# A change to a kernel

A Trainium2 kernel in Tile for eight cores. Each change is traced through the code before it is run; then its result is given, and at the end why.

## The inputs

From the reference program:

~~~python
kernel_name = 'mk_adaln_d1_jaxref_r4_ba4b26'
~~~

The reference program's inputs, by name, type and shape, before any split over the cores:

~~~text
L0_attn_inputs: bfloat16 [8, 1024, 256]
L0_attn_w_in: bfloat16 [768, 256]
L0_attn_w_out: bfloat16 [256, 256]
L0_attn_b_out: bfloat16 [256]
L0_ffn_W_r: bfloat16 [256, 256]
L0_ffn_W_k: bfloat16 [256, 256]
L0_ffn_W_v: bfloat16 [256, 256]
L0_ffn_mu_r: bfloat16 [256]
L0_ffn_mu_k: bfloat16 [256]
L0_c: bfloat16 [8, 256]
L0_wmod: bfloat16 [256, 1536]
~~~

## The kernel

This version passes the check below.

~~~python
import concourse.bass as bass
import concourse.tile as tile
from concourse import mybir
from concourse.libnrt import ArmIdentity, get_dma_mask_from_physical, logical_to_physical_core_id
BF = mybir.dt.bfloat16
F32 = mybir.dt.float32
ALU = mybir.AluOpType
ACT = mybir.ActivationFunctionType
AX = ("core_a", "core_b", "hbm")
NB = 8
H, HD = 16, 16
EPS = 1e-5
def input_shard_spec():
    return {"L0_attn_inputs": (AX, None, None), "L0_c": (AX, None)}
def _target(arm):
    base = arm.logical - arm.logical % 8
    phys = logical_to_physical_core_id(base)
    return phys, ArmIdentity(phys, n=128).pa
def kernel(tc, ins, outs):
    nc = tc.nc
    x_d, w_in_d, w_out_d, b_out_d = (ins[k] for k in ("L0_attn_inputs", "L0_attn_w_in", "L0_attn_w_out", "L0_attn_b_out"))
    wr_d, wk_d, wv_d = ins["L0_ffn_W_r"], ins["L0_ffn_W_k"], ins["L0_ffn_W_v"]
    mur_d, muk_d, c_d, wmod_d = ins["L0_ffn_mu_r"], ins["L0_ffn_mu_k"], ins["L0_c"], ins["L0_wmod"]
    out_d = outs[0]
    RING = 2
    LAG = 4
    import contextlib
    with contextlib.ExitStack() as st:
        cst = st.enter_context(tc.sbuf_pool(name="cst", bufs=1))
        wk = st.enter_context(tc.sbuf_pool(name="wk", bufs=3))
        pp = st.enter_context(tc.sbuf_pool(name="pp", bufs=LAG + 3))
        ps_s = st.enter_context(tc.psum_pool(name="ps_s", bufs=RING))
        ps_a = st.enter_context(tc.psum_pool(name="ps_a", bufs=1))
        ps_m = st.enter_context(tc.psum_pool(name="ps_m", bufs=7 - 2 * RING))
        st.enter_context(tc.manual_schedule())
        xs = cst.tile([128, NB, 256], BF, name="xs")
        xv = x_d[0, :, :].rearrange("(b p) d -> p b d", p=128)
        win = cst.tile([128, 6, 256], BF, name="win")
        wiv = w_in_d[:, :].rearrange("(k p) d -> p k d", p=128)
        wmod = cst.tile([128, 2, 1536], BF, name="wmod")
        wmv = wmod_d[:, :].rearrange("(k p) e -> p k e", p=128)
        ccol = cst.tile([128, 2], BF, name="ccol")
        bcol = cst.tile([128, 2], BF, name="bcol")
        mur = cst.tile([128, 2], BF, name="mur")
        muk = cst.tile([128, 2], BF, name="muk")
        wout = cst.tile([128, 2, 256], BF, name="wout")
        wr = cst.tile([128, 2, 256], BF, name="wr")
        wkk = cst.tile([128, 2, 256], BF, name="wkk")
        wv = cst.tile([128, 2, 256], BF, name="wv")
        nc.sync.dma_start(out=ccol[:], in_=c_d[0, :].rearrange("(k p) -> p k", p=128))
        nc.sync.dma_start(out=xs[:, 0:2, :], in_=xv[:, 0:2, :])
        nc.scalar.dma_start(out=win[:, 0:4, :], in_=wiv[:, 0:4, :])
        nc.sync.dma_start(out=wmod[:, :, 0:512], in_=wmv[:, :, 0:512])
        nc.scalar.dma_start(out=win[:, 4:6, :], in_=wiv[:, 4:6, :])
        nc.sync.dma_start(out=xs[:, 2:4, :], in_=xv[:, 2:4, :])
        nc.sync.dma_start(out=wmod[:, :, 512:1536], in_=wmv[:, :, 512:1536])
        for t, d in ((bcol, b_out_d), (mur, mur_d), (muk, muk_d)):
            nc.sync.dma_start(out=t[:], in_=d[:].rearrange("(k p) -> p k", p=128))
        for t, d in ((wout, w_out_d), (wr, wr_d), (wkk, wk_d), (wv, wv_d)):
            nc.sync.dma_start(out=t[:], in_=d[:, :].rearrange("(k p) d -> p k d", p=128))
        nc.sync.dma_start(out=xs[:, 4:8, :], in_=xv[:, 4:8, :])
        onesb = cst.tile([128, 512], BF, name="onesb")
        nc.vector.memset(onesb[:], 1.0)
        ident = cst.tile([128, 128], BF, name="ident")
        nc.gpsimd.affine_select(out=ident[:], in_=onesb[:, 0:128], compare_op=ALU.is_equal, fill=0.0, base=0,
                                pattern=[[-1, 128]], channel_multiplier=1)
        neghalf = cst.tile([128, 4], F32, name="neghalf")
        nc.gpsimd.memset(neghalf[:], -0.5)
        hm4 = cst.tile([128, 4, 2], F32, name="hm4")
        nc.gpsimd.memset(hm4[:], 0.25)
        nc.gpsimd.affine_select(out=hm4[:], in_=hm4[:], compare_op=ALU.is_ge, fill=0.0, base=0,
                                pattern=[[-16, 4], [-64, 2]], channel_multiplier=1)
        nc.gpsimd.affine_select(out=hm4[:], in_=hm4[:], compare_op=ALU.is_ge, fill=0.0, base=15,
                                pattern=[[16, 4], [64, 2]], channel_multiplier=-1)
        hm = cst.tile([128, 4], F32, name="hm")
        nc.vector.tensor_reduce(out=hm[:], in_=hm4[:], op=ALU.max, axis=mybir.AxisListType.X)
        KT = cst.tile([128, 2, 1024], BF, name="KT")
        QM = cst.tile([128, NB, 2, 4, 128], BF, name="QM")
        V = cst.tile([128, NB, H, HD + 1], BF, name="V")
        h2T = cst.tile([128, 2, 1026], BF, name="h2T")
        xb = cst.tile([128, NB, 256], BF, name="xb")
        y = cst.tile([128, NB, 256], BF, name="y")
        rec = cst.tile([128, NB, H], F32, name="rec")
        recv = cst.tile([128, 8, NB, 256], BF, name="recv")
        wu = ps_s.tile([128, 512], F32, name="wu", tag="S")
        for _ in range(9):
            nc.tensor.matmul(wu[:], lhsT=onesb[:, 0:128], rhs=onesb[:], start=True, stop=True)
        th = cst.tile([128, 2], F32, name="th")
        nc.scalar.activation(out=th[:], in_=ccol[:], func=ACT.Tanh, scale=0.5)
        ch = cst.tile([128, 2], F32, name="ch")
        nc.vector.tensor_scalar(out=ch[:], in0=ccol[:], scalar1=0.5, scalar2=None, op0=ALU.mult)
        silf = cst.tile([128, 2], F32, name="silf")
        nc.vector.scalar_tensor_tensor(out=silf[:], in0=th[:], scalar=1.0, in1=ch[:], op0=ALU.add, op1=ALU.mult)
        sil = cst.tile([128, 2, 2], BF, name="sil")
        nc.vector.tensor_copy(out=sil[:, :, 0], in_=silf[:])
        nc.vector.tensor_tensor(out=sil[:, :, 1], in0=silf[:], in1=sil[:, :, 0], op=ALU.subtract)
        def mod_cols(lo, hi):
            pm = ps_m.tile([128, hi - lo], F32, name="pmod", tag="m")
            for m in range(lo, hi):
                for k in range(2):
                    for s in range(2):
                        nc.tensor.matmul(pm[:, m - lo:m - lo + 1], lhsT=wmod[:, k, m * 128:(m + 1) * 128],
                                         rhs=sil[:, k, s:s + 1], start=(k + s == 0), stop=(k + s == 2))
            return pm
        modT = cst.tile([128, 12], F32, name="modT")
        winT = cst.tile([128, 2, 768], BF, name="winT")
        def ln_stats(src, name):
            st6 = wk.tile([128, 6], F32, name=name + "st", tag=name + "st")
            nc.vector.bn_stats(out=st6[:], in_=src)
            mv = wk.tile([128, 2], F32, name=name + "mv", tag=name + "mv")
            nc.vector.bn_aggr(out=mv[:], in_=st6[:])
            ve = wk.tile([128, 1], F32, name=name + "ve", tag=name + "ve")
            nc.vector.tensor_scalar(out=ve[:], in0=mv[:, 1:2], scalar1=EPS, scalar2=None, op0=ALU.add)
            rs = wk.tile([128, 1], F32, name=name + "rs", tag=name + "rs")
            nc.gpsimd.tensor_tensor(out=rs[:], in0=ve[:], in1=neghalf[:, 0:1], op=ALU.pow)
            return mv, rs
        def ln_apply(src, mv, rs, name):
            xn = wk.tile([128, 256], BF, name=name + "xn", tag=name + "xn")
            nc.vector.tensor_scalar(out=xn[:], in0=src, scalar1=mv[:, 0:1], scalar2=rs[:], op0=ALU.subtract, op1=ALU.mult)
            return xn
        def to_T(xn, dst, sc, bi, name):
            pt = ps_m.tile([128, 2, 128], BF, name=name, tag="m")
            for k in range(2):
                nc.tensor.transpose(pt[:, k, :], xn[:, k * 128:(k + 1) * 128], ident[:])
            for k in range(2):
                nc.vector.tensor_scalar(out=dst(k), in0=pt[:, k, :], scalar1=sc[:, k:k + 1], scalar2=bi[:, k:k + 1],
                                        op0=ALU.mult, op1=ALU.add)
        def prep(i, stats=None):
            if stats is None:
                stats = ln_stats(xs[:, i, :], "l1")
                yield 3
            xn = ln_apply(xs[:, i, :], *stats, "l1")
            yield
            hT = wk.tile([128, 2, 128], BF, name="hT", tag="hT")
            to_T(xn, lambda k: hT[:, k, :], modT[:, 2:4], modT[:, 0:2], "phT")
            yield
            pk = ps_m.tile([128, 2, 2, 128], F32, name="pqk", tag="m")
            for s in range(2):
                for g in range(2):
                    for k in range(2):
                        nc.tensor.matmul(pk[:, s, g, :], lhsT=winT[:, k, s * 256 + g * 128:s * 256 + (g + 1) * 128], rhs=hT[:, k, :],
                                         start=(k == 0), stop=(k == 1))
            qT = wk.tile([128, 2, 128], BF, name="qT", tag="qT")
            nc.vector.tensor_copy(out=qT[:], in_=pk[:, 0, :, :])
            nc.vector.tensor_copy(out=KT[:, :, i * 128:(i + 1) * 128], in_=pk[:, 1, :, :])
            for e in range(4):
                nc.vector.tensor_scalar(out=QM[:, i, :, e, :], in0=qT[:], scalar1=hm[:, e:e + 1], scalar2=None, op0=ALU.mult)
            yield
            pv = ps_m.tile([128, 256], F32, name="pv", tag="m")
            for k in range(2):
                nc.tensor.matmul(pv[:], lhsT=hT[:, k, :], rhs=winT[:, k, 512:768], start=(k == 0), stop=(k == 1))
            nc.vector.tensor_copy(out=V[:, i, :, 0:HD], in_=pv[:].rearrange("p (h d) -> p h d", h=H))
            yield
        W = {}
        gates = cst.tile([128, 4], F32, name="gates")
        mus = cst.tile([128, 8], F32, name="mus")
        bbc = cst.tile([128, 256], BF, name="bbc")
        def weights2():
            pm = mod_cols(4, 12)
            nc.vector.tensor_copy(out=modT[:, 4:12], in_=pm[:])
            yield
            nc.vector.tensor_scalar(out=modT[:, 8:10], in0=modT[:, 8:10], scalar1=1.0, scalar2=None, op0=ALU.add)
            sgs, abs_ = [], []
            for o, m, f in ((0, 4, 1.0), (2, 10, 0.5)):
                sg = cst.tile([128, 2], F32, name=f"sg{o}")
                nc.vector.tensor_scalar(out=sg[:], in0=modT[:, m:m + 2], scalar1=0.0, scalar2=2.0 * f, op0=ALU.is_ge, op1=ALU.mult)
                ab = cst.tile([128, 2], F32, name=f"ab{o}")
                nc.vector.tensor_scalar(out=ab[:], in0=modT[:, m:m + 2], scalar1=-1.0, scalar2=0.25, op0=ALU.mult, op1=ALU.max)
                sgs.append(sg), abs_.append(ab)
            for o, m, f in ((0, 4, 1.0), (2, 10, 0.5)):
                nc.vector.tensor_tensor(out=abs_[o // 2][:], in0=modT[:, m:m + 2], in1=abs_[o // 2][:], op=ALU.max)
            for o, m in ((0, mur), (4, muk)):
                nc.vector.tensor_copy(out=mus[:, o:o + 2], in_=m[:])
                nc.vector.tensor_scalar(out=mus[:, o + 2:o + 4], in0=m[:], scalar1=-1.0, scalar2=1.0, op0=ALU.mult, op1=ALU.add)
            for o, m, f in ((0, 4, 1.0), (2, 10, 0.5)):
                nc.vector.scalar_tensor_tensor(out=gates[:, o:o + 2], in0=sgs[o // 2][:], scalar=-f, in1=abs_[o // 2][:], op0=ALU.add, op1=ALU.mult)
            yield
            bg = cst.tile([128, 2], F32, name="bg")
            nc.vector.tensor_tensor(out=bg[:], in0=bcol[:], in1=gates[:, 0:2], op=ALU.mult)
            bls = []
            for k in range(2):
                bl = cst.tile([128, 128], BF, name=f"bl{k}")
                nc.vector.tensor_scalar(out=bl[:], in0=onesb[:, 0:128], scalar1=bg[:, k:k + 1], scalar2=None, op0=ALU.mult)
                bls.append(bl)
            yield
            pb = ps_m.tile([128, 256], F32, name="pb", tag="m")
            for k in range(2):
                nc.tensor.matmul(pb[:, k * 128:(k + 1) * 128], lhsT=bls[k][:], rhs=ident[:], start=True, stop=True)
            nc.vector.tensor_copy(out=bbc[:], in_=pb[:])
            yield
            def tr(src, name):
                pt = ps_m.tile([128, 2, 256], BF, name=name, tag="m")
                for k in range(2):
                    for e in range(2):
                        nc.tensor.transpose(pt[:, k, e * 128:(e + 1) * 128], src[:, e, k * 128:(k + 1) * 128], ident[:])
                return pt
            for src, o, name in ((wout, 0, "woT"), (wv, 2, "wvT")):
                g = cst.tile([128, 2, 256], BF, name=name + "g")
                for e in range(2):
                    nc.vector.tensor_scalar(out=g[:, e, :], in0=src[:, e, :], scalar1=gates[:, o + e:o + e + 1], scalar2=None, op0=ALU.mult)
                yield
                pt = tr(g, name + "p")
                t = cst.tile([128, 2, 256], BF, name=name)
                nc.vector.tensor_copy(out=t[:], in_=pt[:])
                W[name] = t
                yield
            for src, o, name in ((wkk, 4, "wkT"), (wr, 0, "wrT")):
                pt = tr(src, name + "p")
                W[name] = [cst.tile([128, 2, 256], BF, name=f"{name}{s}") for s in range(2)]
                for s in range(2):
                    for k in range(2):
                        nc.vector.tensor_scalar(out=W[name][s][:, k, :], in0=pt[:, k, :], scalar1=mus[:, o + 2 * s + k:o + 2 * s + k + 1], scalar2=None, op0=ALU.mult)
                yield
        A = {}
        def normalise(i, acc):
            nc.vector.reciprocal(out=rec[:, i, :], in_=acc[:, :, HD])
            A[i] = cst.tile([128, H, HD], BF, name=f"A{i}")
            nc.vector.tensor_tensor(out=A[i][:], in0=acc[:, :, 0:HD], in1=rec[:, i, :].unsqueeze(2).to_broadcast([128, H, HD]), op=ALU.mult)
        def post(i):
            pt = ps_m.tile([128, 2, 128], BF, name="paT", tag="m")
            Af = A[i][:].rearrange("p h d -> p (h d)")
            for k in range(2):
                nc.tensor.transpose(pt[:, k, :], Af[:, k * 128:(k + 1) * 128], ident[:])
            aT = wk.tile([128, 2, 128], BF, name="aT", tag="aT")
            nc.vector.tensor_copy(out=aT[:], in_=pt[:])
            nc.gpsimd.tensor_tensor(out=xb[:, i, :], in0=xs[:, i, :], in1=bbc[:], op=ALU.add)
            yield
            po = ps_m.tile([128, 256], F32, name="po", tag="m")
            for k in range(2):
                nc.tensor.matmul(po[:], lhsT=aT[:, k, :], rhs=W["woT"][:, k, :], start=(k == 0), stop=(k == 1))
            x1 = wk.tile([128, 256], BF, name="x1", tag="x1")
            nc.vector.tensor_tensor(out=x1[:], in0=po[:], in1=xb[:, i, :], op=ALU.add)
            stats = ln_stats(x1[:], "l2")
            yield 3
            xn = ln_apply(x1[:], *stats, "l2")
            yield
            o = 2 + i * 128
            to_T(xn, lambda k: h2T[:, k, o:o + 128], modT[:, 8:10], modT[:, 6:8], "ph2T")
            yield
            pk = ps_m.tile([128, 2, 128], F32, name="pfk", tag="m")
            for d in range(2):
                n = 0
                for s in range(2):
                    for k in range(2):
                        nc.tensor.matmul(pk[:, d, :], lhsT=W["wkT"][s][:, k, d * 128:(d + 1) * 128], rhs=h2T[:, k, o - s:o - s + 128], start=(n == 0), stop=(n == 3))
                        n += 1
            kr = wk.tile([128, 2, 128], BF, name="kr", tag="kr")
            nc.vector.tensor_scalar(out=kr[:], in0=pk[:], scalar1=0.0, scalar2=None, op0=ALU.max)
            k2 = wk.tile([128, 2, 128], BF, name="k2", tag="k2")
            nc.vector.tensor_tensor(out=k2[:], in0=kr[:], in1=kr[:], op=ALU.mult)
            yield
            pr = ps_m.tile([128, 256], F32, name="pfr", tag="m")
            n = 0
            for s in range(2):
                for k in range(2):
                    nc.tensor.matmul(pr[:], lhsT=h2T[:, k, o - s:o - s + 128], rhs=W["wrT"][s][:, k, :], start=(n == 0), stop=(n == 3))
                    n += 1
            t = wk.tile([128, 256], BF, name="t", tag="t")
            nc.scalar.activation(out=t[:], in_=pr[:], func=ACT.Tanh, scale=0.5)
            yield
            pv = ps_m.tile([128, 256], F32, name="pfv", tag="m")
            for d in range(2):
                nc.tensor.matmul(pv[:], lhsT=k2[:, d, :], rhs=W["wvT"][:, d, :], start=(d == 0), stop=(d == 1))
            u = wk.tile([128, 256], BF, name="u", tag="u")
            nc.vector.scalar_tensor_tensor(out=u[:], in0=t[:], scalar=1.0, in1=pv[:], op0=ALU.add, op1=ALU.mult)
            nc.vector.tensor_tensor(out=y[:, i, :], in0=x1[:], in1=u[:], op=ALU.add)
            yield
        ov = out_d[:, :, :].rearrange("r (b p) d -> p r b d", p=128)
        with tc.collective(replica_groups=[list(range(8))], shared_outs=[recv[:]], sems=NB) as cc:
            def send(i):
                for arm in tc.SwitchCoreId([mybir.EngineType.Pool, mybir.EngineType.SP], n=128):
                    phys, pa = _target(arm)
                    r = arm.logical % 8
                    if r:
                        cc.remote_dma(recv[:, r, i, :], y[:, i, :], remote_sem=cc.sems[i], pid=pa.pnc, routing_id=pa.rid,
                                      dma_engine_mask=get_dma_mask_from_physical(int(arm), phys))
                    else:
                        if i == 0:
                            cc.wait_entry_barrier(synchronizes=[recv[:]])
                        tot = 0
                        for q in range(int(arm) // 8 * 8, int(arm) // 8 * 8 + 8):
                            if q != int(arm):
                                tot += bin(get_dma_mask_from_physical(q, int(arm))).count("1")
                        cc.wait_inc(cc.sems[i], tot, acquire=[recv[:, 1:8, i, :]])
                        nc.sync.dma_start(out=ov[:, 0, i, :], in_=y[:, i, :])
                        nc.sync.dma_start(out=ov[:, 1:8, i, :], in_=recv[:, 1:8, i, :])
            units = [(i, j, g) for i in range(NB) for j in [i] + list(range(i)) for g in range(2)]
            N = len(units)
            first_of = {i: min(n for n, x in enumerate(units) if x[0] == i) for i in range(NB)}
            last_of = {i: max(n for n, x in enumerate(units) if x[0] == i) for i in range(NB)}
            acc = {}
            pend = {}
            def scores(n):
                i, j, g = units[n]
                S = ps_s.tile([128, 2, 4, 128], F32, name="S", tag="S")
                for t in range(2):
                    b = 64 * t
                    nc.tensor.matmul(S[:, t], lhsT=KT[b:b + 64, g, j * 128:(j + 1) * 128], rhs=QM[b:b + 64, i, g],
                                     start=True, stop=True, tile_position=(b, 0))
                P = pp.tile([128, 8, 128], BF, name="P", tag="P")
                nc.scalar.activation(out=P[:], in_=S[:].rearrange("p t e q -> p (t e) q"), func=ACT.Exp)
                if j == i:
                    nc.gpsimd.affine_select(out=P[:], in_=P[:], compare_op=ALU.is_ge, fill=0.0, base=0,
                                            pattern=[[0, 8], [1, 128]], channel_multiplier=-1)
                pend[n] = P
            def values(n):
                i, j, g = units[n]
                P = pend.pop(n)
                if n == first_of[i]:
                    acc[i] = ps_a.tile([128, H, HD + 1], F32, name="acc", tag="acc")
                for e in range(8):
                    h = g * 8 + e
                    nc.tensor.matmul(acc[i][:, h, :], lhsT=P[:, e, :], rhs=V[:, j, h, :],
                                     start=(n == first_of[i] and e == 0), stop=(n == last_of[i] and e == 7), skip_group_check=True)
                if n == last_of[i]:
                    normalise(i, acc.pop(i))
            st0 = ln_stats(xs[:, 0, :], "l1")
            st1 = ln_stats(xs[:, 1, :], "l1")
            nc.gpsimd.memset(V[:, :, :, HD:HD + 1], 1.0)
            nc.gpsimd.memset(h2T[:, :, 0:2], 0.0)
            pT = [ps_s.tile([128, 4, 256], BF, name="pwT", tag="S") for k in range(1)]
            for e in range(4):
                for k in range(2):
                    nc.tensor.transpose(pT[0][:, e, k * 128:(k + 1) * 128], win[:, e, k * 128:(k + 1) * 128], ident[:])
            pm = mod_cols(0, 4)
            nc.vector.tensor_copy(out=modT[:, 0:2], in_=pm[:, 0:2])
            nc.vector.tensor_scalar(out=modT[:, 2:4], in0=pm[:, 2:4], scalar1=1.0, scalar2=None, op0=ALU.add)
            nc.scalar.activation(out=winT[:, :, 0:512].rearrange("p k (e f) -> p e k f", e=4),
                                 in_=pT[0][:].rearrange("p e (k f) -> p e k f", k=2), func=ACT.Copy)
            pT2 = ps_s.tile([128, 2, 256], BF, name="pwT2", tag="S")
            for e in range(2):
                for k in range(2):
                    nc.tensor.transpose(pT2[:, e, k * 128:(k + 1) * 128], win[:, 4 + e, k * 128:(k + 1) * 128], ident[:])
            nc.scalar.activation(out=winT[:, :, 512:768].rearrange("p k (e f) -> p e k f", e=2),
                                 in_=pT2[:].rearrange("p e (k f) -> p e k f", k=2), func=ACT.Copy)
            for _ in prep(0, st0):
                pass
            class Side:
                def __init__(self, name, gen, at):
                    self.name, self.gen, self.at = name, gen, at
            side = []
            done = set()
            sends = []
            def advance(x, now, gap):
                try:
                    w = next(x.gen)
                    x.at = now + max(gap, w or 0) if gap > 1 else now + 1
                except StopIteration:
                    side.remove(x)
                    done.add(x.name)
                    if x.name[0] == "o":
                        sends.append((now + 3, int(x.name[1:])))
            def step(now, rate, gap=2):
                ran = 0
                for x in list(side):
                    if ran < rate and x.at <= now:
                        advance(x, now, gap)
                        ran += 1
            def flush_sends(now):
                for x in list(sends):
                    if x[0] <= now:
                        send(x[1])
                        sends.remove(x)
            preps = [1, 2, 3, 4, 5, 6, 7]
            start_at = {1: 0, 2: 0, 3: 3, 4: 8, 5: 16, 6: 28, 7: 42}
            for i in range(1, NB):
                side.append(Side(f"p{i}", prep(i, st1 if i == 1 else None), start_at[i]))
            side.insert(2, Side("w", weights2(), 1))
            n = 0
            while n < N + LAG:
                if n < N:
                    i = units[n][0]
                    while i and f"p{i}" not in done:
                        advance([x for x in side if x.name == f"p{i}"][0], n, 1)
                    scores(n)
                if n >= LAG:
                    m = n - LAG
                    values(m)
                    if m == last_of[units[m][0]]:
                        side.append(Side(f"o{units[m][0]}", post(units[m][0]), n + 1))
                step(n, 2, 2 if n > 6 else 1)
                flush_sends(n)
                n += 1
            while side or sends:
                step(n, 3, 1)
                flush_sends(n)
                n += 1
~~~

## The check

Each version is built for the chip and then run in the instruction-level simulator with its race detector on. The run must end, and the outputs must be finite and agree with the reference within bounds. A version can fail by a data race, a semaphore race, a deadlock, NaN or inf, wrong values, a read of memory that it has not written, or a refusal by the build. The simulator fills memory that was never written with NaN and refuses most reads of bytes that still belong to an earlier tile. Tile gives a tile its slot at its first write; tiles of one tag take their slots in the order in which the code first writes them, while other ready work may be reordered; a deadlock over slots is found when the kernel is built.

## Change 1, to the kernel above

~~~diff
--- before.py
+++ after.py
@@ -47,11 +47,11 @@
         wr = cst.tile([128, 2, 256], BF, name="wr")
         wkk = cst.tile([128, 2, 256], BF, name="wkk")
         wv = cst.tile([128, 2, 256], BF, name="wv")
-        nc.sync.dma_start(out=ccol[:], in_=c_d[0, :].rearrange("(k p) -> p k", p=128))
         nc.sync.dma_start(out=xs[:, 0:2, :], in_=xv[:, 0:2, :])
-        nc.scalar.dma_start(out=win[:, 0:4, :], in_=wiv[:, 0:4, :])
+        nc.scalar.dma_start(out=ccol[:], in_=c_d[0, :].rearrange("(k p) -> p k", p=128))
+        nc.sync.dma_start(out=win[:, 0:4, :], in_=wiv[:, 0:4, :])
         nc.sync.dma_start(out=wmod[:, :, 0:512], in_=wmv[:, :, 0:512])
-        nc.scalar.dma_start(out=win[:, 4:6, :], in_=wiv[:, 4:6, :])
+        nc.sync.dma_start(out=win[:, 4:6, :], in_=wiv[:, 4:6, :])
         nc.sync.dma_start(out=xs[:, 2:4, :], in_=xv[:, 2:4, :])
         nc.sync.dma_start(out=wmod[:, :, 512:1536], in_=wmv[:, :, 512:1536])
         for t, d in ((bcol, b_out_d), (mur, mur_d), (muk, muk_d)):
@@ -83,17 +83,9 @@
         rec = cst.tile([128, NB, H], F32, name="rec")
         recv = cst.tile([128, 8, NB, 256], BF, name="recv")
         wu = ps_s.tile([128, 512], F32, name="wu", tag="S")
-        for _ in range(9):
+        for _ in range(6):
             nc.tensor.matmul(wu[:], lhsT=onesb[:, 0:128], rhs=onesb[:], start=True, stop=True)
-        th = cst.tile([128, 2], F32, name="th")
-        nc.scalar.activation(out=th[:], in_=ccol[:], func=ACT.Tanh, scale=0.5)
-        ch = cst.tile([128, 2], F32, name="ch")
-        nc.vector.tensor_scalar(out=ch[:], in0=ccol[:], scalar1=0.5, scalar2=None, op0=ALU.mult)
-        silf = cst.tile([128, 2], F32, name="silf")
-        nc.vector.scalar_tensor_tensor(out=silf[:], in0=th[:], scalar=1.0, in1=ch[:], op0=ALU.add, op1=ALU.mult)
         sil = cst.tile([128, 2, 2], BF, name="sil")
-        nc.vector.tensor_copy(out=sil[:, :, 0], in_=silf[:])
-        nc.vector.tensor_tensor(out=sil[:, :, 1], in0=silf[:], in1=sil[:, :, 0], op=ALU.subtract)
         def mod_cols(lo, hi):
             pm = ps_m.tile([128, hi - lo], F32, name="pmod", tag="m")
             for m in range(lo, hi):
@@ -113,26 +105,36 @@
             nc.vector.tensor_scalar(out=ve[:], in0=mv[:, 1:2], scalar1=EPS, scalar2=None, op0=ALU.add)
             rs = wk.tile([128, 1], F32, name=name + "rs", tag=name + "rs")
             nc.gpsimd.tensor_tensor(out=rs[:], in0=ve[:], in1=neghalf[:, 0:1], op=ALU.pow)
-            return mv, rs
+            return mv[:, 0:1], rs[:]
+        mv1 = cst.tile([128, NB, 2], F32, name="mv1")
+        ve1 = cst.tile([128, NB], F32, name="ve1")
+        rs1 = cst.tile([128, NB], F32, name="rs1")
+        def ln1_moments(i):
+            st6 = wk.tile([128, 6], F32, name="l1st", tag="l1st")
+            nc.vector.bn_stats(out=st6[:], in_=xs[:, i, :])
+            nc.vector.bn_aggr(out=mv1[:, i, :], in_=st6[:])
+        def ln1_rstd(lo, hi):
+            nc.vector.tensor_scalar(out=ve1[:, lo:hi], in0=mv1[:, lo:hi, 1], scalar1=EPS, scalar2=None, op0=ALU.add)
+            nc.gpsimd.tensor_tensor(out=rs1[:, lo:hi], in0=ve1[:, lo:hi], in1=neghalf[:, 0:hi - lo], op=ALU.pow)
         def ln_apply(src, mv, rs, name):
             xn = wk.tile([128, 256], BF, name=name + "xn", tag=name + "xn")
-            nc.vector.tensor_scalar(out=xn[:], in0=src, scalar1=mv[:, 0:1], scalar2=rs[:], op0=ALU.subtract, op1=ALU.mult)
+            nc.vector.tensor_scalar(out=xn[:], in0=src, scalar1=mv, scalar2=rs, op0=ALU.subtract, op1=ALU.mult)
             return xn
-        def to_T(xn, dst, sc, bi, name):
+        def to_T(xn, dst, sc, bi, name, act=False):
             pt = ps_m.tile([128, 2, 128], BF, name=name, tag="m")
             for k in range(2):
                 nc.tensor.transpose(pt[:, k, :], xn[:, k * 128:(k + 1) * 128], ident[:])
             for k in range(2):
-                nc.vector.tensor_scalar(out=dst(k), in0=pt[:, k, :], scalar1=sc[:, k:k + 1], scalar2=bi[:, k:k + 1],
-                                        op0=ALU.mult, op1=ALU.add)
-        def prep(i, stats=None):
-            if stats is None:
-                stats = ln_stats(xs[:, i, :], "l1")
-                yield 3
-            xn = ln_apply(xs[:, i, :], *stats, "l1")
+                if act and k == 0:
+                    nc.scalar.activation(out=dst(k), in_=pt[:, k, :], func=ACT.Identity, scale=sc[:, k:k + 1], bias=bi[:, k:k + 1])
+                else:
+                    nc.vector.tensor_scalar(out=dst(k), in0=pt[:, k, :], scalar1=sc[:, k:k + 1], scalar2=bi[:, k:k + 1],
+                                            op0=ALU.mult, op1=ALU.add)
+        def prep(i, early=False):
+            xn = ln_apply(xs[:, i, :], mv1[:, i, 0:1], rs1[:, i:i + 1], "l1")
             yield
             hT = wk.tile([128, 2, 128], BF, name="hT", tag="hT")
-            to_T(xn, lambda k: hT[:, k, :], modT[:, 2:4], modT[:, 0:2], "phT")
+            to_T(xn, lambda k: hT[:, k, :], modT[:, 2:4], modT[:, 0:2], "phT", act=early)
             yield
             pk = ps_m.tile([128, 2, 2, 128], F32, name="pqk", tag="m")
             for s in range(2):
@@ -142,7 +144,10 @@
                                          start=(k == 0), stop=(k == 1))
             qT = wk.tile([128, 2, 128], BF, name="qT", tag="qT")
             nc.vector.tensor_copy(out=qT[:], in_=pk[:, 0, :, :])
-            nc.vector.tensor_copy(out=KT[:, :, i * 128:(i + 1) * 128], in_=pk[:, 1, :, :])
+            if early:
+                nc.scalar.activation(out=KT[:, :, i * 128:(i + 1) * 128], in_=pk[:, 1, :, :], func=ACT.Copy)
+            else:
+                nc.vector.tensor_copy(out=KT[:, :, i * 128:(i + 1) * 128], in_=pk[:, 1, :, :])
             for e in range(4):
                 nc.vector.tensor_scalar(out=QM[:, i, :, e, :], in0=qT[:], scalar1=hm[:, e:e + 1], scalar2=None, op0=ALU.mult)
             yield
@@ -150,6 +155,13 @@
             for k in range(2):
                 nc.tensor.matmul(pv[:], lhsT=hT[:, k, :], rhs=winT[:, k, 512:768], start=(k == 0), stop=(k == 1))
             nc.vector.tensor_copy(out=V[:, i, :, 0:HD], in_=pv[:].rearrange("p (h d) -> p h d", h=H))
+            yield
+        def ln1_late():
+            for i in range(4, NB):
+                ln1_moments(i)
+                if i % 2:
+                    yield
+            ln1_rstd(4, NB)
             yield
         W = {}
         gates = cst.tile([128, 4], F32, name="gates")
@@ -216,7 +228,7 @@
             nc.vector.reciprocal(out=rec[:, i, :], in_=acc[:, :, HD])
             A[i] = cst.tile([128, H, HD], BF, name=f"A{i}")
             nc.vector.tensor_tensor(out=A[i][:], in0=acc[:, :, 0:HD], in1=rec[:, i, :].unsqueeze(2).to_broadcast([128, H, HD]), op=ALU.mult)
-        def post(i):
+        def post(i, tail=False):
             pt = ps_m.tile([128, 2, 128], BF, name="paT", tag="m")
             Af = A[i][:].rearrange("p h d -> p (h d)")
             for k in range(2):
@@ -235,7 +247,7 @@
             xn = ln_apply(x1[:], *stats, "l2")
             yield
             o = 2 + i * 128
-            to_T(xn, lambda k: h2T[:, k, o:o + 128], modT[:, 8:10], modT[:, 6:8], "ph2T")
+            to_T(xn, lambda k: h2T[:, k, o:o + 128], modT[:, 8:10], modT[:, 6:8], "ph2T", act=tail)
             yield
             pk = ps_m.tile([128, 2, 128], F32, name="pfk", tag="m")
             for d in range(2):
@@ -314,27 +326,51 @@
                                      start=(n == first_of[i] and e == 0), stop=(n == last_of[i] and e == 7), skip_group_check=True)
                 if n == last_of[i]:
                     normalise(i, acc.pop(i))
-            st0 = ln_stats(xs[:, 0, :], "l1")
-            st1 = ln_stats(xs[:, 1, :], "l1")
+            ln1_moments(0)
+            th = cst.tile([128, 2], F32, name="th")
+            nc.scalar.activation(out=th[:], in_=ccol[:], func=ACT.Tanh, scale=0.5)
+            ch = cst.tile([128, 2], F32, name="ch")
+            nc.vector.tensor_scalar(out=ch[:], in0=ccol[:], scalar1=0.5, scalar2=None, op0=ALU.mult)
+            silf = cst.tile([128, 2], F32, name="silf")
+            nc.vector.scalar_tensor_tensor(out=silf[:], in0=th[:], scalar=1.0, in1=ch[:], op0=ALU.add, op1=ALU.mult)
+            nc.vector.tensor_copy(out=sil[:, :, 0], in_=silf[:])
+            nc.vector.tensor_tensor(out=sil[:, :, 1], in0=silf[:], in1=sil[:, :, 0], op=ALU.subtract)
+            ln1_moments(1)
+            ln1_rstd(0, 2)
             nc.gpsimd.memset(V[:, :, :, HD:HD + 1], 1.0)
             nc.gpsimd.memset(h2T[:, :, 0:2], 0.0)
-            pT = [ps_s.tile([128, 4, 256], BF, name="pwT", tag="S") for k in range(1)]
+            pT = ps_s.tile([128, 4, 256], BF, name="pwT", tag="S")
             for e in range(4):
                 for k in range(2):
-                    nc.tensor.transpose(pT[0][:, e, k * 128:(k + 1) * 128], win[:, e, k * 128:(k + 1) * 128], ident[:])
+                    nc.tensor.transpose(pT[:, e, k * 128:(k + 1) * 128], win[:, e, k * 128:(k + 1) * 128], ident[:])
+            nc.scalar.activation(out=winT[:, :, 0:256].rearrange("p k (e f) -> p e k f", e=2),
+                                 in_=pT[:, 0:2, :].rearrange("p e (k f) -> p e k f", k=2), func=ACT.Copy)
+            xns = prep(0, True), prep(1, True)
+            for x in xns:
+                next(x)
+            nc.vector.tensor_copy(out=winT[:, :, 256:512].rearrange("p k (e f) -> p e k f", e=2),
+                                  in_=pT[:, 2:4, :].rearrange("p e (k f) -> p e k f", k=2))
             pm = mod_cols(0, 4)
             nc.vector.tensor_copy(out=modT[:, 0:2], in_=pm[:, 0:2])
             nc.vector.tensor_scalar(out=modT[:, 2:4], in0=pm[:, 2:4], scalar1=1.0, scalar2=None, op0=ALU.add)
-            nc.scalar.activation(out=winT[:, :, 0:512].rearrange("p k (e f) -> p e k f", e=4),
-                                 in_=pT[0][:].rearrange("p e (k f) -> p e k f", k=2), func=ACT.Copy)
+            next(xns[0])
+            next(xns[1])
+            next(xns[0])
             pT2 = ps_s.tile([128, 2, 256], BF, name="pwT2", tag="S")
             for e in range(2):
                 for k in range(2):
                     nc.tensor.transpose(pT2[:, e, k * 128:(k + 1) * 128], win[:, 4 + e, k * 128:(k + 1) * 128], ident[:])
             nc.scalar.activation(out=winT[:, :, 512:768].rearrange("p k (e f) -> p e k f", e=2),
                                  in_=pT2[:].rearrange("p e (k f) -> p e k f", k=2), func=ACT.Copy)
-            for _ in prep(0, st0):
-                pass
+            scores(0)
+            scores(1)
+            next(xns[1])
+            ln1_moments(2)
+            ln1_moments(3)
+            ln1_rstd(2, 4)
+            for x in xns:
+                for _ in x:
+                    pass
             class Side:
                 def __init__(self, name, gen, at):
                     self.name, self.gen, self.at = name, gen, at
@@ -353,7 +389,7 @@
             def step(now, rate, gap=2):
                 ran = 0
                 for x in list(side):
-                    if ran < rate and x.at <= now:
+                    if ran < rate and x.at <= now and (x.name[0] != "o" or "w" in done):
                         advance(x, now, gap)
                         ran += 1
             def flush_sends(now):
@@ -361,12 +397,11 @@
                     if x[0] <= now:
                         send(x[1])
                         sends.remove(x)
-            preps = [1, 2, 3, 4, 5, 6, 7]
-            start_at = {1: 0, 2: 0, 3: 3, 4: 8, 5: 16, 6: 28, 7: 42}
-            for i in range(1, NB):
-                side.append(Side(f"p{i}", prep(i, st1 if i == 1 else None), start_at[i]))
-            side.insert(2, Side("w", weights2(), 1))
-            n = 0
+            done |= {"p0", "p1"}
+            for name, gen, at in (("p2", prep(2), 2), ("p3", prep(3), 3), ("l", ln1_late(), 6), ("w", weights2(), 5),
+                                  ("p4", prep(4), 12), ("p5", prep(5), 18), ("p6", prep(6), 28), ("p7", prep(7), 42)):
+                side.append(Side(name, gen, at))
+            n = 2
             while n < N + LAG:
                 if n < N:
                     i = units[n][0]
@@ -377,8 +412,8 @@
                     m = n - LAG
                     values(m)
                     if m == last_of[units[m][0]]:
-                        side.append(Side(f"o{units[m][0]}", post(units[m][0]), n + 1))
-                step(n, 2, 2 if n > 6 else 1)
+                        side.append(Side(f"o{units[m][0]}", post(units[m][0], units[m][0] == NB - 1), n + 1))
+                step(n, 2, 1 if n < 8 or n > 58 else 2)
                 flush_sends(n)
                 n += 1
             while side or sends:
~~~

### Trace

1. The hunks in order.
- DMA heads: `ccol` moves to the scalar queue; both `win` loads move to sync, after `xs[:, 0:2]`.
- Warm-up matmuls fall from 9 to 6 on `wu` (tag S); the `th/ch/silf/sil` block leaves this place.
- `ln_stats` returns APs `mv[:, 0:1], rs[:]`; new `cst` tiles `mv1`, `ve1`, `rs1`; helpers `ln1_moments`, `ln1_rstd`.
- `ln_apply` takes APs; `to_T` gains `act` (ScalarE Identity for k=0); `prep` takes `early` and loses its stats stage.
- `KT` is written by ScalarE when early; new generator `ln1_late`.
- `post` gains `tail`.
- The prologue is reordered: `sil` chain, `pT`, `winT` in three parts, preps 0 and 1 interleaved, `scores(0)`, `scores(1)` emitted early.
- `step` blocks "o" sides until "w" is done; a new side list; `n` starts at 2; new gaps.

2. PSUM banks. `S` is [128,2,4,128] F32 = 4096 bytes, 2 banks, times RING 2 = 4. `acc` is 16*17*4 = 1088 bytes, 1 bank. `m` has bufs 7-4 = 3, with `pqk` 2*2*128*4 = 2048 bytes, 1 bank each. The total is 8, and no pool is changed. `pwT` is 4*256*2 = 2048 bytes in one S slot.

3. SBUF growth: `mv1` 64 bytes, `ve1` 32, `rs1` 32, before padding. The removed tags `l1mv`, `l1ve`, `l1rs` free some. Growth is small.

4. `sil` written before read. `mod_cols(0, 4)` reads `sil`; the new writes stand after `ln1_moments(0)`, before `mod_cols(0, 4)`. `th` reads `ccol`, loaded from the scalar queue. Closed.

5. S tag order: `wu` (slot 0), `pwT` (slot 1), `pwT2` (slot 0 after the matmuls on `wu`), then S0 (slot 1), S1 (slot 0), S2, and so on. S0 needs the readers of `pwT`: ScalarE `winT[:, :, 0:256]` and vector `winT[:, :, 256:512]`, both emitted before `pwT2`. S1 needs the `pwT2` evacuation, a ScalarE Copy emitted before `scores(0)`. No cycle.

Is `wu` ever read? It is not, as before; its release waits on its writers.

6. m tag order in the prologue: `pmod`(0), `phT`0(1), `phT`1(2), `pqk`0(0, after the modT evacuation), then `pqk`1(1), `pv`0(2), `pv`1(0). With three slots, does any next write wait on something behind it on its own engine? `pqk`0 waits on the vector `modT` ops, emitted earlier. `pqk`1 is written by PE after `scores(1)` and waits on `phT`0's reads: ScalarE k=0 and vector k=1, both earlier. `pv`0 needs `phT`1's readers, earlier. Each wait points backward in program order, so no cycle follows.

7. Generator stages. `prep`: yield after xn (1), after hT (2), after pqk (3), after pv (4). `for x in xns: next(x)` gives the two xn. `next(xns[0])` hT0, `next(xns[1])` hT1, `next(xns[0])` qk0. `scores(0)`, `scores(1)`: units[0] = (0,0,0), units[1] = (0,0,1). These read `KT[.., 0:128]` and `QM[:, 0]`, written by qk0. `next(xns[1])` does qk1. The final loop does pv0 then pv1. `V[:, 0]` is therefore written before `values(0)`, which first runs at n = 4. Closed.

The `pqk` for s=0 uses `winT` columns 0:256 and s=1 uses 256:512. Does the split of `winT` match? e in 0:2 lands at (e f) columns 0:256; e in 2:4 at 256:512. `winT[:, :, 256:512].rearrange("p k (e f) -> p e k f", e=2)` against `pT[:, 2:4, :].rearrange("p e (k f) -> p e k f", k=2)` gives [128,2,2,128] on both sides. Right. `pv` reads 512:768, written by the `pwT2` evacuation before it in program order.

8. Bank sharing of `pwT`: ScalarE reads 0:2 and VectorE reads 2:4 of one bank. The Trainium skill says reads of one bank by two engines collide in hardware. Is this ordered? Tile's tracker serializes any same-bank pair of two engines within a tensor. The same applies to `to_T` with `act` (ScalarE k=0, vector k=1 of `phT`) and `pqk` (vector qT, ScalarE KT). In the passing code, ACT and DVE never shared a PSUM tile's reads, yet manual scheduling changes ordering, not dependency tracking. `manual_schedule` itself is unseen; the dependencies still come from the access hook. Closed on that line.

9. Operand legality. `nc.scalar.activation(... func=ACT.Identity, scale=sc[:, k:k + 1], bias=bi[...])`: `modT` is F32 in SBUF, [128,1], which the ScalarE page allows as pointer operands. `sc` is `modT[:, 2:4]`, sliced again; for `post`, `modT[:, 8:10]`. `out = func(scale*in + bias)` equals mult-then-add. The input is BF PSUM, readable; output BF SBUF. Table sets: identity and copy are filler in each set. `neghalf[:, 0:hi - lo]` has 4 columns; hi-lo is 2, 2, 4. `mv1[:, lo:hi, 1]` is [128,n] with step 2, matching `ve1[:, lo:hi]`. GpSimd pow on SBUF F32 as before. `bn_aggr(out=mv1[:, i, :])` is [128,2].

`ln_apply`: scalars `mv1[:, i, 0:1]` [128,1] and `rs1[:, i:i+1]`, both F32. The l2 caller passes `*stats`, now two APs, matching the new body.

10. LN1 statistics before use. `ln1_moments(0)`, `(1)`, `ln1_rstd(0,2)` precede the first preps. 2 and 3 with `ln1_rstd(2,4)` precede the loop; they need `xs[:, 2:4]`, loaded. 4..7 come from "l", three `next` to write the rstd: i=4,5 yield; i=6,7 yield; rstd yield. Does p4 always follow it? The list order is p2, p3, l, w, p4, .... Rate 2, n from 2.
- n=2: p2 stage 1 (at 2). gap 1 gives at = now+1.
- n=3: p2, p3. n=4: p2, p3. n=5: p2 stage 4, p3. units index 2 starts i=1 (2 units per (i,j): i=0 is 0..1, i=1 is 2..5, i=2 is 6..11, i=3 is 12..19, i=4 is 20..29, i=5 30..41, i=6 42..55, i=7 56..71). p1 is in `done`.
- n=6: `while i and "p2" not in done`: p2 has its fifth next pending, giving StopIteration; done. Then step: p3 stage 4 and l (at 6). n=7: p3 ends, l second. 
- n=8: gap 2; l third (rstd), w first. l ends at n=10. p4 starts at 12. So `rs1[:, 4:8]` is written at n=8, before p4 at n>=12.

`advance` with name "l": `x.name[0] == "o"` is false. Removal from `side` while iterating `list(side)` is safe.

11. "w" progress: `weights2` yields: pm, gates, bl, pb, woT g, woT, wvT g, wvT, wkT, wrT = 10, then StopIteration: 11 advances at every 2. From n=8: 8,10,...,28. p4 takes other slots from n=12; w precedes p4 in the list, so w is never starved (l finished at 10). Is `w` read before it exists? `post(0)` is appended at n = 1+4 = 5, blocked until "w" is done at about 28. Good: `W["woT"]`, `bbc` and the second modT part exist.

12. The delayed posts. o0, o1 (last_of 5, n=9), o2 (11, n=15), o3 (19, n=23) wait until 28. `A[i]` are separate `cst` tiles; `acc` (bufs 1) is released by `normalise`. Order of posts: o1 reads `h2T[o-1]` written by o0's stage. Side order: p5, p6, p7 are earlier in the list, then o0, o1, o2, o3. Rate 2 with list priority: o0 starts at n=28 or later and o1 alongside in the same step or later. Could o1's pfk stage be emitted before o0's `to_T`? Both have the same per-stage pacing; o0 is earlier in the list, so o0 runs whenever o1 runs if `x.at` permits. With the same stages done, o0's at is at most o1's when it started no later, and both take `yield 3` at the same stage. o1 stays one stage or more behind or equal, and on equal, o0 is emitted first. Closed. With gap 1, `yield 3` is ignored, both equally.

13. wk slots, bufs 3: `x1` lives from po to the final y, stages 2 to 7. How many posts can be open? If o0, o1, o2, o3 are all available, rate 2 with gap 2 lets two run on even steps and two others on odd steps: four open posts. `x1` of o3 would need o0's slot, released after o0's last read. PE/vector order: o3's x1 write on vector waits for o0's `y` add, emitted later on the same vector queue: a deadlock. Check by hand. n=28: in list: w (ends), p6 (at 28), p7 (42), o0..o3. p5 begins at 18; p4 12,14,16,18,20 (with n=20 forcing). At n=20 p4 must be done: stages 12,14,16,18, then forced. p5 at 18,20,22,24,26. Step 28: w ends on rate 1, p6 takes the second (at=30). n=29: p6 not due; o0, o1 stage 1 (at 31). n=30: p6 stage 2 and o2 stage 1 (o0, o1 not due; at 32). n=31: o0, o1 stage 2: x1 slots 0 and 1; `yield 3` gives at 34. n=32: p6 stage 3, o2 stage 2: x1 slot 2 (at 35). n=33: o3 stage 1 (at 35). n=34: p6 stage 4, o0 stage 3 (at 36). o4 needs last_of 29, n=33: appended with at 34. n=35: o1 (at 34) stage 3, o2 (at 35) stage 3; rate full, o3 waits. n=36: p6 ends, o0 stage 4 (at 38). n=37: o1 stage 4, o2 stage 4 (at 39). n=38: o0 stage 5 (at 40), then o3 stage 2: its x1 is the fourth, while o0 still has stages 6 and 7 (`x1` read in `y`) to come.

14. Check of o0's stages: 1 paT, 2 x1 (`yield 3`), 3 ln_apply, 4 to_T, 5 pfk, 6 pfr, 7 pfv and y. After 38 o0 has done 5 of 7. o3's x1 takes slot 0, held until `y[:, 0, :]`'s add at stage 7, emitted later on VectorE. Under `manual_schedule` program order per engine, o3's x1 add waits on an instruction behind it on its own queue. Would a scheduler free to reorder save it? The name says manual, and tiles of one tag take slots in written order; other ready work may be reordered. If VectorE work behind it could pass, o0's tail could finish. This rests on unseen builder behaviour, but the in-order reading gives a cycle.

15. Recheck of p6 at 28: `step` at n=28. w first advance: at n=5, w.at=5 but p2 and p3 take rate 2; n=6: p3, l; n=7: p3 end, l stage 2 (at 8); n=8: l, w with gap 2. w: 8..28, eleventh at 28. Confirmed; w is "done" inside that step. The passing code started posts one by one as rows ended and w ran early, so fewer overlapped.

16. Forecast: data flow, banks and statistics close. The backlog of posts opens a fourth `x1` in three slots, which the build meets as a slot deadlock.

Verdict before the run: it deadlocks (chance of passing: 23 in 100).

### Result

The version deadlocked.

~~~text
concourse.bass_interp.DeadlockException: Deadlock detected!
Tile x1_1162 (needed by I-1163, InstTensorTensor from kernel.py::244) is waiting for a slot of tag 'x1' (without tag= or offset=, a tile's tag is its name) of pool 'wk' (bufs=3); all of that tag's slots are held by x1_1023, x1_968, x1_981.
Tile pfr_1224 (needed by I-1225, InstMatmult from kernel.py::268) is waiting for a slot of tag 'm' of pool 'ps_m' (bufs=3); all of that tag's slots are held by pfk_1185, pfk_1198, po_1159.
If the tiles on a line above must be live at the same time, raise bufs= for their tag or give some of them another tag.
Core 0, ins I-1165, InstBNStats from kernel.py::101 deadlocked waiting for instruction I-1163, InstTensorTensor from kernel.py::244 to complete in instruction I-1165
Core 0, ins I-1167, InstBNStatsAggregate from kernel.py::103 deadlocked waiting for instruction I-1165, InstBNStats from kernel.py::101 to complete in instruction I-1167
Core 0, ins I-1169, InstTensorScalarPtr from kernel.py::105 deadlocked waiting for instruction I-1167, InstBNStatsAggregate from kernel.py::103 to complete in instruction I-1169
Core 0, ins I-1171, InstTensorTensor from kernel.py::107 deadlocked waiting for instruction I-1169, InstTensorScalarPtr from kernel.py::105 to complete in instruction I-1171
Core 0, ins I-1195, InstTensorScalarPtr from kernel.py::260 deadlocked waiting for instruction I-1169, InstTensorScalarPtr from kernel.py::105 to start in instruction I-1195
Core 0, ins I-1197, InstTensorTensor from kernel.py::262 deadlocked waiting for instruction I-1195, InstTensorScalarPtr from kernel.py::260 to complete in instruction I-1197
Core 0, ins I-1208, InstTensorScalarPtr from kernel.py::260 deadlocked waiting for instruction I-1195, InstTensorScalarPtr from kernel.py::260 to start in instruction I-1208
Core 0, ins I-1208, InstTensorScalarPtr from kernel.py::260 deadlocked waiting for instruction I-1197, InstTensorTensor from kernel.py::262 to start in instruction I-1208
[cut]
~~~

## Trying a fix

Step 13 found it: `x1_1162` is o3's fourth `x1`, and the three holders, likely the first three posts, free a slot only at later VectorE adds. `pfr_1224` follows, because `po_1159` needs that add. A repair must admit at most three open posts, matching `bufs=3`.

~~~diff
--- before.py
+++ after.py
@@ -390,5 +390,5 @@
                 ran = 0
                 for x in list(side):
-                    if ran < rate and x.at <= now and (x.name[0] != "o" or "w" in done):
+                    if ran < rate and x.at <= now and (x.name[0] != "o" or ("w" in done and x in [z for z in side if z.name[0] == "o"][:3])):
                         advance(x, now, gap)
                         ran += 1
~~~

A fourth post starts only after an earlier one has ended, so every `wk` tag of `post` has at most three live tiles. By hand, o0 to o2 run from n=29 to 45, o3 to o5 from 46 to 62, then o6 and o7. Each post's `to_T` is still emitted before its successor's `pfk`. No space is added. The risk left is a second fault, such as a race or wrong value in the reordered prologue, which the deadlock hid. Chance of passing: 87 in 100.

The patched version passed the check.

The run confirms that the build finds slots and that the rest of the change passes; the patched version was not run on a chip. The patch cures the fault by holding later posts back, and gives up the overlap of a fourth post. "A repair must admit at most three open posts" is too strong: more slots for `x1` in `wk` would also mend that shortage, as the message suggests.

## Why change 1 failed

The rule is that of the check: a tile gets its slot at its first write, so that write must not wait for a reader that itself waits for the write, as here a reader emitted later on the same in-order engine does. The gate `"w" in done` released four posts close together, and they alternated under rate 2.

The kernel before the change had the same three slots but no gate, so posts could start as each row ended. The patched version bounds the open posts at the number of slots.

On a chip. The build stops while the instructions are being ordered, so no program exists and nothing reaches a chip.

The trace in hindsight. The forecast of a deadlock was right, and steps 13 and 14 decided it. Step 13 is false at "p5 at 18,20,22,24,26": at n=18 "w" and p4 fill rate 2, so p5 runs at 19, 21, 23, 25 and ends at 27. From n=28 on the trace's schedule holds. Step 14 left open whether VectorE work could pass the stuck add, "unseen builder behaviour"; in the message I-1195 waits for I-1169 to start, so the work behind it on that engine keeps its order. Step 15's "fewer overlapped" in the passing code was not counted. Step 8 closed the bank sharing with `manual_schedule` unseen; the patched version keeps that sharing and passes.

To carry over. When a change holds back several generators and releases them together, count how many tiles of each rotating tag are live at once in the emitted order. Where the count exceeds `bufs`, check that the last readers of the oldest tile can run without the first write of the new one, through every engine's order and every dependency.
